# A change to a kernel

A Trainium2 kernel in Tile for eight cores. Each change is traced through the code before it is run; then its result is given, and at the end why.

## The inputs

From the reference program:

~~~python
kernel_name = 'mk_cond_resid_d1_seqx_r2_7e819d'
_drawn_inputs = setup_float32
def setup_float32(seed: int=0):
    np.random.seed(seed)
    _w = jnp.asarray
    def _rec_inputs():
        import jax
        import jax.numpy as jnp
        _rk = jax.random.key(0)
        x = -0.000125 + 0.9999 * jax.random.normal(jax.random.fold_in(_rk, 1), (8, 512, 512), jnp.float32)
        _lenS = 512 - jax.random.randint(jax.random.fold_in(_rk, 7), (8,), 0, max(1, 512 // 4) + 1, jnp.int32)
        _lenS2 = 512 - jax.random.randint(jax.random.fold_in(_rk, 8), (8,), 0, max(1, 512 // 4) + 1, jnp.int32)
        cond_1024 = -0.00493535 + 1.00056 * jax.random.normal(jax.random.fold_in(_rk, 11), (8, 512), jnp.float32)
        return (x, cond_1024)
    x, cond_1024 = _rec_inputs()
    def _L0_cond_setup():
        import jax, jax.numpy as jnp
        import numpy as np
        import math
        N, T, D, H = (64, 256, 512, 512)
        def lstm_forward(x, h0, Wx, Wh, b):
            Hd = h0.shape[1]
            xW = jnp.einsum('ntd,dg->ntg', x, Wx) + b
            c0 = jnp.zeros_like(h0)
            def step(carry, xw_t):
                prev_h, prev_c = carry
                a = xw_t + prev_h @ Wh
                i = jax.nn.sigmoid(a[:, :Hd])
                f = jax.nn.sigmoid(a[:, Hd:2 * Hd])
                o = jax.nn.sigmoid(a[:, 2 * Hd:3 * Hd])
                g = jnp.tanh(a[:, 3 * Hd:])
                next_c = f * prev_c + i * g
                next_h = o * jnp.tanh(next_c)
                return ((next_h, next_c), next_h)
            (_, _), hs = jax.lax.scan(step, (h0, c0), jnp.swapaxes(xW, 0, 1))
            return jnp.swapaxes(hs, 0, 1)
        key = jax.random.key(0)
        k1, k2, k3, k4 = jax.random.split(key, 4)
        x = jax.random.normal(k1, (N, T, D), dtype=jnp.float32)
        h0 = jax.random.normal(k2, (N, H), dtype=jnp.float32)
        Wx = jax.random.normal(k3, (D, 4 * H), dtype=jnp.float32) / math.sqrt(D)
        Wh = jax.random.normal(k4, (H, 4 * H), dtype=jnp.float32) / math.sqrt(H)
        b = jnp.zeros((4 * H,), dtype=jnp.float32)
        return {'x': x, 'h0': h0, 'Wx': Wx, 'Wh': Wh, 'b': b}
    _L0_cond_all = _L0_cond_setup()
    _L0_cond_in = {k: v for k, v in _L0_cond_all.items() if k in ('Wx', 'Wh', 'b')}
    del _L0_cond_all
    return {'x': x, 'cond_1024': cond_1024, 'L0_cond_Wx': _L0_cond_in['Wx'], 'L0_cond_Wh': _L0_cond_in['Wh'], 'L0_cond_b': _L0_cond_in['b']}
def setup_float32(seed=0):
    import zlib
    import numpy as np
    out = dict(_drawn_inputs(seed))
    spreads = {'L0_cond_b': (0.0, 0.1)}
    factors = {}
    for name, (base, spread) in spreads.items():
        noise = np.random.default_rng([zlib.crc32(name.encode()), seed]).standard_normal(out[name].shape)
        drawn = base * np.exp(spread * noise) if base else spread * noise
        out[name] = jnp.asarray(drawn.astype(out[name].dtype))
    for name, factor in factors.items():
        out[name] = (out[name] * factor).astype(out[name].dtype)
    return out
def setup_inputs():
    return {k: jnp.asarray(v).astype(jnp.bfloat16) for k, v in setup_float32(0).items()}
~~~

## The kernel

This version passes the check below.

~~~python
import concourse.bass as bass
import concourse.tile as tile
from concourse import mybir
from concourse.masks import make_identity
BF = mybir.dt.bfloat16
F32 = mybir.dt.float32
I32 = mybir.dt.int32
AF = mybir.ActivationFunctionType
OP = mybir.AluOpType
AX = mybir.AxisListType
ET = mybir.EngineType
N, T, D, H = 8, 512, 512, 512
W = 20
L = 8
S = 8
C = S * N
NJ = 11
PC = NJ * N
THR = 2.0 ** -6
def input_shard_spec():
    return {}
def kernel(tc, ins, outs):
    nc = tc.nc
    x, cond, Wx, Wh, b = (ins[k] for k in ("x", "cond_1024", "L0_cond_Wx", "L0_cond_Wh", "L0_cond_b"))
    out = outs[0]
    pid = nc.partition_id()
    def wcol(t):
        g, r = divmod(t, 8)
        gate, m = divmod(r, 2)
        return gate * 512 + (g * 2 + m) * 128
    with (
        tc.sbuf_pool(name="const", bufs=1) as const,
        tc.sbuf_pool(name="work", bufs=2) as work,
        tc.psum_pool(name="pg", bufs=2) as pg,
        tc.psum_pool(name="pp", bufs=2) as pp,
    ):
        wx = [const.tile([128, 2048], BF, name=f"wx{k}") for k in range(4)]
        wh = [const.tile([128, 2048], BF, name=f"wh{k}") for k in range(4)]
        xN = [const.tile([PC, D], BF, name=f"xN{f}") for f in range(8)]
        xT = [const.tile([128, 4, PC], BF, name=f"xT{f}") for f in range(8)]
        xw = [const.tile([128, 16, PC], BF, name=f"xw{f}") for f in range(8)]
        rows = [(16 + 64) if f >= 4 else PC for f in range(8)]
        own = x[:, bass.ds(pid * 64, 64), :].rearrange("n (j f) d -> f j n d", f=8)
        hoff = ((pid + 7) % 8) * 64 + 44
        halo = x[:, bass.ds(hoff, 20), :]
        def load_x(f, eng):
            nh = 3 if f < 4 else 2
            src = halo[:, f : f + 8 * (nh - 1) + 1 : 8, :].rearrange("n j d -> j n d")
            eng.dma_start(out=xN[f][0 : nh * 8, :], in_=src)
            eng.dma_start(out=xN[f][nh * 8 : nh * 8 + 64, :], in_=own[(f + 4) % 8])
        load_x(0, nc.sync)
        brow = const.tile([16, 128], BF, name="brow")
        bv = b[:].rearrange("(q g m p) -> g q m p", q=4, g=2, m=2)
        for g in range(2):
            nc.scalar.dma_start(out=brow[g * 8 : g * 8 + 8, :], in_=bv[g])
        for k in range(4):
            (nc.scalar if k % 2 else nc.sync).dma_start(out=wx[k][:], in_=Wx[k * 128 : k * 128 + 128, :])
        load_x(1, nc.sync)
        crow = const.tile([8, 512], BF, name="crow")
        nc.scalar.dma_start(out=crow[:], in_=cond[:, :])
        for k in range(4):
            (nc.scalar if k % 2 else nc.sync).dma_start(out=wh[k][:], in_=Wh[k * 128 : k * 128 + 128, :])
        for f in range(2, 8):
            load_x(f, nc.sync)
        zid = const.tile([128, 256], BF, name="zid")
        nc.gpsimd.memset(zid[:], 0.0)
        nc.gpsimd.affine_select(out=zid[:, 0:128], in_=zid[:, 0:128], compare_op=OP.not_equal, fill=1.0,
                                base=0, pattern=[[-1, 128]], channel_multiplier=1)
        ident = zid[:, 0:128]
        selO = []
        for a in (2, 3):
            t = const.tile([128, 128], BF, name=f"selO{a}")
            nc.gpsimd.memset(t[:], 0.0)
            nc.gpsimd.tensor_copy(t[:, 64:128], zid[:, a * 8 : a * 8 + 64])
            selO.append(t)
        tab = const.tile([128, 3, 8], F32, name="tab")
        nc.gpsimd.memset(tab[:], 0.0)
        nc.gpsimd.memset(tab[:, 0, 0:1], -30000.0)
        nc.gpsimd.memset(tab[:, 1, 0:1], 1.0)
        nc.gpsimd.memset(tab[:, 2, 0:7], 1.0)
        msk = const.tile([128, 3, 1], F32, name="msk")
        nc.vector.tensor_copy(msk[:], tab[:, :, bass.ds(pid, 1)])
        mneg, m0, mk = msk[:, 0, :], msk[:, 1, :], msk[:, 2, :]
        ptb = pp.tile([128, 4, PC], BF, name="ptr")
        nc.tensor.transpose(ptb[:, 0, 0:16], brow[:], ident[0:16, 0:16])
        bT = const.tile([128, 16], F32, name="bT")
        nc.vector.tensor_copy(bT[:], ptb[:, 0, 0:16])
        bF = []
        for nh in (3, 2):
            t = const.tile([128, 16, PC], BF, name=f"bF{nh}")
            nc.gpsimd.tensor_copy(t[:], bT[:].unsqueeze(2).to_broadcast([128, 16, PC]))
            for g in range(2):
                v = t[:, g * 8 : g * 8 + 2, 0 : nh * 8]
                nc.gpsimd.tensor_scalar(v, v, mneg, None, OP.add)
            bF.append(t)
        ptc = pp.tile([128, 4, PC], BF, name="ptr")
        for k in range(4):
            nc.tensor.transpose(ptc[:, k, 0:8], crow[:, k * 128 : k * 128 + 128], ident[0:8, 0:8])
        h0T = const.tile([128, 4, 8], BF, name="h0T")
        nc.vector.tensor_copy(h0T[:], ptc[:, :, 0:8])
        def precompute(f):
            r = rows[f]
            pt = pp.tile([128, 4, PC], BF, name="ptr")
            for k in range(4):
                nc.tensor.transpose(pt[:, k, 0:r], xN[f][0:r, k * 128 : k * 128 + 128], ident[0:r, 0:r])
            nc.vector.tensor_copy(xT[f][:, :, 0:r], pt[:, :, 0:r])
            for q in range(4):
                ps = pp.tile([128, 4, PC], F32, name="pre")
                for u in range(4):
                    o = wcol(q * 4 + u)
                    for k in range(4):
                        nc.tensor.matmul(ps[:, u, 0:r], wx[k][:, o : o + 128], xT[f][:, k, 0:r],
                                         start=(k == 0), stop=(k == 3))
                nc.vector.tensor_tensor(xw[f][:, q * 4 : q * 4 + 4, 0:r], ps[:, :, 0:r],
                                        bF[0 if f < 4 else 1][:, q * 4 : q * 4 + 4, 0:r], OP.add)
        def inject_h0():
            ps = pp.tile([128, 16, 8], F32, name="pre")
            for t in range(16):
                o = wcol(t)
                for k in range(4):
                    nc.tensor.matmul(ps[:, t, :], wh[k][:, o : o + 128], h0T[:, k, :], start=(k == 0), stop=(k == 3))
            v = xw[W % 8][:, :, (W // 8) * 8 : (W // 8) * 8 + 8]
            nc.vector.scalar_tensor_tensor(v, ps[:], m0, v, OP.mult, OP.add)
        c = [[const.tile([128, 2 * C], F32, name=f"c{g}_{i}") for g in range(2)] for i in range(2)]
        snap_h = const.tile([128, 4, C], BF, name="snap_h")
        snap_c = const.tile([128, 4, C], F32, name="snap_c")
        snd = const.tile([128, 2, 4, 8], F32, name="snd")
        rcv = const.tile([128, 9, 64], F32, name="rcv")
        nxt = const.tile([128, 2, 32], F32, name="nxt")
        hist = [const.tile([128, 4, 2, C], BF, name=f"hist{i}") for i in range(4)]
        ysb = [const.tile([128, 512], BF, name=f"y{i}") for i in range(4)]
        every = [const.tile([128, 8, 512], BF, name=f"every{i}") for i in range(4)]
        flg = const.tile([128, 1], F32, name="flg")
        flgs = const.tile([128, 8], F32, name="flgs")
        dif = const.tile([128, 2, 4, C], F32, name="dif")
        with tc.collective(replica_groups=[list(range(8))],
                           shared_outs=[rcv[:], flgs[:]] + [e[:] for e in every], sems=6) as cc:
            hprev = None
            for k in range(W + L):
                f, a = k % 8, k // 8
                if k < 8:
                    if k == 0:
                        precompute(0)
                if k + 1 < 8:
                    precompute(k + 1)
                if k == 3:
                    inject_h0()
                ps = [pg.tile([128, 8, C], F32, name=f"ps{g}") for g in range(2)]
                for g in range(2):
                    nc.tensor.matmul(ps[g][:], ident, xw[f][:, g * 8 : g * 8 + 8, a * 8 : a * 8 + C],
                                     start=True, stop=(k == 0), skip_group_check=True)
                if k > 0:
                    for hh in range(2):
                        for g in range(2):
                            for kk in (2 * hh, 2 * hh + 1):
                                for t in range(8):
                                    o = wcol(g * 8 + t)
                                    nc.tensor.matmul(ps[g][:, t, :], wh[kk][:, o : o + 128], hprev(kk),
                                                     start=False, stop=(kk == 3), skip_group_check=True)
                if k < W:
                    if k == W - 1:
                        ht = snap_h
                    else:
                        ht = work.tile([128, 4, C], BF, name="h")
                    hcur = lambda kk, ht=ht: ht[:, kk, :]
                    hgrp = lambda g, ht=ht: ht[:, 2 * g : 2 * g + 2, :]
                else:
                    i, par = divmod(k - W, 2)
                    ht = hist[i]
                    hcur = lambda kk, ht=ht, par=par: ht[:, kk, par, :]
                    hgrp = lambda g, ht=ht, par=par: ht[:, 2 * g : 2 * g + 2, par, :]
                for g in range(2):
                    gs = work.tile([128, 8, C], BF, name=f"gs{g}")
                    nc.scalar.activation(gs[:, 0:6, :], ps[g][:, 0:6, :], AF.Sigmoid)
                    nc.scalar.activation(gs[:, 6:8, :], ps[g][:, 6:8, :], AF.Tanh)
                    cn = c[k % 2][g]
                    cnv = cn[:].rearrange("p (m c) -> p m c", m=2)
                    if k == 0:
                        nc.vector.tensor_tensor(cnv, gs[:, 0:2, :], gs[:, 6:8, :], OP.mult)
                    else:
                        co = c[(k + 1) % 2][g][:].rearrange("p (m c) -> p m c", m=2)
                        fc = work.tile([128, 2, C], F32, name=f"fc{g}")
                        ig = work.tile([128, 2, C], BF, name=f"ig{g}")
                        nc.vector.tensor_tensor(fc[:], gs[:, 2:4, :], co, OP.mult)
                        nc.vector.tensor_tensor(ig[:], gs[:, 0:2, :], gs[:, 6:8, :], OP.mult)
                        nc.vector.tensor_tensor(cnv, fc[:], ig[:], OP.add)
                    th = work.tile([128, 2, C], BF, name=f"th{g}")
                    nc.scalar.activation(th[:], cnv, AF.Tanh)
                    nc.vector.tensor_tensor(hgrp(g), gs[:, 4:6, :], th[:], OP.mult)
                    if k == W - 1:
                        nc.gpsimd.tensor_copy(snap_c[:, 2 * g : 2 * g + 2, :], cnv)
                hprev = hcur
                if k == W - 1:
                    nc.gpsimd.tensor_copy(snd[:, 0], snap_h[:, :, 0:8])
                    nc.gpsimd.tensor_copy(snd[:, 1], snap_c[:, :, 0:8])
                    inc = cc.remote_dma_broadcast_einops(rcv[:, 0:8, :], snd[:].rearrange("p a b c -> p (a b c)"),
                                                         remote_sem=cc.sems[4], repeat="R p f -> S p R f")
                    cc.wait_inc(cc.sems[4], inc, acquire=[rcv[:]])
                    nc.gpsimd.memset(rcv[:, 8, :], 0.0)
                    nc.gpsimd.tensor_scalar(nxt[:], rcv[:, bass.ds(pid + 1, 1), :], mk, None, OP.mult)
                if k >= W and (k - W) % 2 == 1:
                    i = (k - W) // 2
                    fe, ae = (k - 1) % 8, (k - 1) // 8
                    fo, ao = k % 8, k // 8
                    yp = pp.tile([128, 512], F32, name="pre")
                    nc.tensor.matmul(yp[:], zid[0 : rows[fe], ae * 8 : ae * 8 + 128], xN[fe][0 : rows[fe], :],
                                     start=True, stop=False, skip_group_check=True)
                    nc.tensor.matmul(yp[:], selO[ao - 2][0 : rows[fo], :], xN[fo][0 : rows[fo], :],
                                     start=False, stop=False, skip_group_check=True)
                    for kk in range(4):
                        nc.tensor.matmul(yp[:, kk * 128 : kk * 128 + 128],
                                         hist[i][:, kk].rearrange("p a c -> p (a c)"), ident,
                                         start=False, stop=(kk == 3), skip_group_check=True)
                    nc.vector.tensor_copy(ysb[i][:], yp[:])
                    inc = cc.remote_dma_broadcast_einops(every[i][:], ysb[i][:], remote_sem=cc.sems[i],
                                                         repeat="R p f -> S p R f")
                    cc.wait_inc(cc.sems[i], inc, acquire=[every[i][:]])
                    for par in range(2):
                        o = out[:, :, :].rearrange("n (r s k) d -> k s n r d", r=8, s=8)[2 * i + par]
                        for s in range(8):
                            p0 = par * 64 + s * 8
                            (nc.sync if s % 2 else nc.scalar).dma_start(out=o[s], in_=every[i][p0 : p0 + 8, :, :])
            fin_h = hist[3]
            last = (W + L - 1) % 2
            for g in range(2):
                cl = c[last][g][:].rearrange("p (m c) -> p m c", m=2)
                ms = slice(2 * g, 2 * g + 2)
                nc.vector.tensor_tensor(dif[:, 0, ms, 0:56], fin_h[:, ms, 1, 0:56], snap_h[:, ms, 8:64], OP.subtract)
                nc.vector.tensor_tensor(dif[:, 1, ms, 0:56], cl[:, :, 0:56], snap_c[:, ms, 8:64], OP.subtract)
                nx = nxt[:].rearrange("p a (m c) -> p a m c", m=4)
                nc.vector.scalar_tensor_tensor(dif[:, 0, ms, 56:64], fin_h[:, ms, 1, 56:64], mk, nx[:, 0, ms, :],
                                               OP.mult, OP.subtract)
                nc.vector.scalar_tensor_tensor(dif[:, 1, ms, 56:64], cl[:, :, 56:64], mk, nx[:, 1, ms, :],
                                               OP.mult, OP.subtract)
            nc.vector.tensor_reduce(flg[:], dif[:].rearrange("p a b c -> p (a b c)"), AX.X, OP.max,
                                    apply_absolute_value=True)
            inc = cc.remote_dma_broadcast_einops(flgs[:], flg[:], remote_sem=cc.sems[5], repeat="R p f -> S p (R f)")
            cc.wait_inc(cc.sems[5], inc, acquire=[flgs[:]])
        ind = const.tile([128, 8], BF, name="ind")
        ones = const.tile([128, 1], BF, name="ones")
        nc.vector.memset(ones[:], 1.0)
        nc.vector.tensor_scalar(ind[:], flgs[:], THR, None, OP.is_gt)
        pf = pp.tile([1, 8], F32, name="pre")
        nc.tensor.matmul(pf[:], ones[:], ind[:], start=True, stop=True)
        cnt = const.tile([1, 1], I32, name="cnt")
        cntf = const.tile([1, 1], F32, name="cntf")
        nc.vector.tensor_reduce(cntf[:], pf[:], AX.X, OP.add)
        nc.vector.tensor_copy(cnt[:], cntf[:])
~~~

## The check

Each version is built for the chip and then run in the instruction-level simulator with its race detector on. The run must end, and the outputs must be finite and agree with the reference within bounds. A version can fail by a data race, a semaphore race, a deadlock, NaN or inf, wrong values, a read of memory that it has not written, or a refusal by the build. The simulator fills memory that was never written with NaN and refuses most reads of bytes that still belong to an earlier tile. Tile gives a tile its slot at its first write; tiles of one tag take their slots in the order in which the code first writes them, while other ready work may be reordered; a deadlock over slots is found when the kernel is built.

## Change 1, to the kernel above

~~~diff
--- before.py
+++ after.py
@@ -1,7 +1,6 @@
 import concourse.bass as bass
 import concourse.tile as tile
 from concourse import mybir
-from concourse.masks import make_identity
 BF = mybir.dt.bfloat16
 F32 = mybir.dt.float32
 I32 = mybir.dt.int32
@@ -10,13 +9,14 @@
 AX = mybir.AxisListType
 ET = mybir.EngineType
 N, T, D, H = 8, 512, 512, 512
-W = 20
-L = 8
-S = 8
-C = S * N
-NJ = 11
-PC = NJ * N
+W = 18
+L = 11
+S = 45
+K = W + L
+NJ = 47
+GROUPS = ((0,), (1,), (2, 3))
 THR = 2.0 ** -6
+assert K - 1 + L * (S - 1) == T
 def input_shard_spec():
     return {}
 def kernel(tc, ins, outs):
@@ -24,225 +24,199 @@
     x, cond, Wx, Wh, b = (ins[k] for k in ("x", "cond_1024", "L0_cond_Wx", "L0_cond_Wh", "L0_cond_b"))
     out = outs[0]
     pid = nc.partition_id()
-    def wcol(t):
-        g, r = divmod(t, 8)
-        gate, m = divmod(r, 2)
-        return gate * 512 + (g * 2 + m) * 128
     with (
         tc.sbuf_pool(name="const", bufs=1) as const,
         tc.sbuf_pool(name="work", bufs=2) as work,
-        tc.psum_pool(name="pg", bufs=2) as pg,
+        tc.psum_pool(name="pg", bufs=1) as pg,
+        tc.psum_pool(name="pt", bufs=1) as ptp,
         tc.psum_pool(name="pp", bufs=2) as pp,
     ):
-        wx = [const.tile([128, 2048], BF, name=f"wx{k}") for k in range(4)]
+        wx = [const.tile([128, 4, 512], BF, name=f"wx{q}") for q in range(4)]
         wh = [const.tile([128, 2048], BF, name=f"wh{k}") for k in range(4)]
-        xN = [const.tile([PC, D], BF, name=f"xN{f}") for f in range(8)]
-        xT = [const.tile([128, 4, PC], BF, name=f"xT{f}") for f in range(8)]
-        xw = [const.tile([128, 16, PC], BF, name=f"xw{f}") for f in range(8)]
-        rows = [(16 + 64) if f >= 4 else PC for f in range(8)]
-        own = x[:, bass.ds(pid * 64, 64), :].rearrange("n (j f) d -> f j n d", f=8)
-        hoff = ((pid + 7) % 8) * 64 + 44
-        halo = x[:, bass.ds(hoff, 20), :]
-        def load_x(f, eng):
-            nh = 3 if f < 4 else 2
-            src = halo[:, f : f + 8 * (nh - 1) + 1 : 8, :].rearrange("n j d -> j n d")
-            eng.dma_start(out=xN[f][0 : nh * 8, :], in_=src)
-            eng.dma_start(out=xN[f][nh * 8 : nh * 8 + 64, :], in_=own[(f + 4) % 8])
-        load_x(0, nc.sync)
+        xa = const.tile([NJ, 1, D], BF, name="xa")
+        xb = const.tile([NJ, 10, D], BF, name="xb")
+        xe = const.tile([W - 1, D], BF, name="xe")
+        xT = [const.tile([128, 4, NJ], BF, name=f"xT{f}") for f in range(L)]
+        xw = [const.tile([128, 16, NJ], BF, name=f"xw{f}") for f in range(L)]
+        def xn(f):
+            return xa[:, 0, :] if f == 10 else xb[:, f, :]
+        def nrow(f):
+            return 47 if f <= 5 else 46
+        xs = x[bass.ds(pid, 1), :, :].rearrange("o t d -> (o t) d")
+        xv = xs[0:506, :].rearrange("(j f) d -> j f d", f=L)
+        for lo, hi in ((0, 32), (32, 46)):
+            nc.sync.dma_start(out=xa[lo:hi], in_=xv[lo:hi, 10:11, :])
         brow = const.tile([16, 128], BF, name="brow")
-        bv = b[:].rearrange("(q g m p) -> g q m p", q=4, g=2, m=2)
-        for g in range(2):
-            nc.scalar.dma_start(out=brow[g * 8 : g * 8 + 8, :], in_=bv[g])
-        for k in range(4):
-            (nc.scalar if k % 2 else nc.sync).dma_start(out=wx[k][:], in_=Wx[k * 128 : k * 128 + 128, :])
-        load_x(1, nc.sync)
-        crow = const.tile([8, 512], BF, name="crow")
-        nc.scalar.dma_start(out=crow[:], in_=cond[:, :])
+        nc.scalar.dma_start(out=brow[:], in_=b[:].rearrange("(t p) -> t p", p=128))
+        for q in range(4):
+            (nc.scalar if q % 2 else nc.sync).dma_start(
+                out=wx[q][:], in_=Wx[:, q * 512 : q * 512 + 512].rearrange("(k p) c -> p k c", p=128))
+        for lo, hi in ((0, 32), (32, 46)):
+            nc.sync.dma_start(out=xb[lo:hi], in_=xv[lo:hi, 0:10, :])
+        nc.sync.dma_start(out=xb[46:47, 0:6, :], in_=xs[506:512, :].rearrange("(o f) d -> o f d", o=1))
+        crow = const.tile([1, 512], BF, name="crow")
+        nc.scalar.dma_start(out=crow[:], in_=cond[bass.ds(pid, 1), :])
         for k in range(4):
             (nc.scalar if k % 2 else nc.sync).dma_start(out=wh[k][:], in_=Wh[k * 128 : k * 128 + 128, :])
-        for f in range(2, 8):
-            load_x(f, nc.sync)
-        zid = const.tile([128, 256], BF, name="zid")
+        nc.scalar.dma_start(out=xe[:], in_=xs[0 : W - 1, :])
+        zid = const.tile([128, 384], BF, name="zid")
         nc.gpsimd.memset(zid[:], 0.0)
-        nc.gpsimd.affine_select(out=zid[:, 0:128], in_=zid[:, 0:128], compare_op=OP.not_equal, fill=1.0,
+        nc.gpsimd.affine_select(out=zid[:, 128:256], in_=zid[:, 128:256], compare_op=OP.not_equal, fill=1.0,
                                 base=0, pattern=[[-1, 128]], channel_multiplier=1)
-        ident = zid[:, 0:128]
-        selO = []
-        for a in (2, 3):
-            t = const.tile([128, 128], BF, name=f"selO{a}")
+        ident = zid[:, 128:256]
+        nc.gpsimd.memset(xw[10][:, :, 0:1], 0.0)
+        selO = {}
+        for a in (1, 2):
+            t = const.tile([NJ, 2 * S], BF, name=f"selO{a}")
             nc.gpsimd.memset(t[:], 0.0)
-            nc.gpsimd.tensor_copy(t[:, 64:128], zid[:, a * 8 : a * 8 + 64])
-            selO.append(t)
-        tab = const.tile([128, 3, 8], F32, name="tab")
-        nc.gpsimd.memset(tab[:], 0.0)
-        nc.gpsimd.memset(tab[:, 0, 0:1], -30000.0)
-        nc.gpsimd.memset(tab[:, 1, 0:1], 1.0)
-        nc.gpsimd.memset(tab[:, 2, 0:7], 1.0)
-        msk = const.tile([128, 3, 1], F32, name="msk")
-        nc.vector.tensor_copy(msk[:], tab[:, :, bass.ds(pid, 1)])
-        mneg, m0, mk = msk[:, 0, :], msk[:, 1, :], msk[:, 2, :]
-        ptb = pp.tile([128, 4, PC], BF, name="ptr")
+            nc.gpsimd.tensor_copy(t[:, S : 2 * S], zid[0:NJ, 128 + a : 128 + a + S])
+            selO[a] = t
+        ptb = ptp.tile([128, 4, 48], BF, name="ptr")
         nc.tensor.transpose(ptb[:, 0, 0:16], brow[:], ident[0:16, 0:16])
         bT = const.tile([128, 16], F32, name="bT")
         nc.vector.tensor_copy(bT[:], ptb[:, 0, 0:16])
-        bF = []
-        for nh in (3, 2):
-            t = const.tile([128, 16, PC], BF, name=f"bF{nh}")
-            nc.gpsimd.tensor_copy(t[:], bT[:].unsqueeze(2).to_broadcast([128, 16, PC]))
-            for g in range(2):
-                v = t[:, g * 8 : g * 8 + 2, 0 : nh * 8]
-                nc.gpsimd.tensor_scalar(v, v, mneg, None, OP.add)
-            bF.append(t)
-        ptc = pp.tile([128, 4, PC], BF, name="ptr")
-        for k in range(4):
-            nc.tensor.transpose(ptc[:, k, 0:8], crow[:, k * 128 : k * 128 + 128], ident[0:8, 0:8])
-        h0T = const.tile([128, 4, 8], BF, name="h0T")
-        nc.vector.tensor_copy(h0T[:], ptc[:, :, 0:8])
+        def pre_T(f):
+            r = nrow(f)
+            pt = ptp.tile([128, 4, 48], BF, name="ptr")
+            for k in range(4):
+                nc.tensor.transpose(pt[:, k, 0:r], xn(f)[0:r, k * 128 : k * 128 + 128], ident[0:r, 0:r])
+            nc.vector.tensor_copy(xT[f][:, :, 0:r], pt[:, :, 0:r])
+        def pre_mm(f, half):
+            r = nrow(f)
+            c0 = 1 if f == 10 else 0
+            ps = pp.tile([128, 8, NJ], F32, name="pre")
+            for u in range(8):
+                q, m = divmod(half * 8 + u, 4)
+                for k in range(4):
+                    nc.tensor.matmul(ps[:, u, 0:r], wx[q][:, k, m * 128 : m * 128 + 128], xT[f][:, k, 0:r],
+                                     start=(k == 0), stop=(k == 3))
+            return ps, r, c0
+        def pre_ev(f, half, st):
+            ps, r, c0 = st
+            nc.vector.tensor_tensor(xw[f][:, half * 8 : half * 8 + 8, c0 : c0 + r], ps[:, :, 0:r],
+                                    bT[:, half * 8 : half * 8 + 8].unsqueeze(2).to_broadcast([128, 8, r]), OP.add)
         def precompute(f):
-            r = rows[f]
-            pt = pp.tile([128, 4, PC], BF, name="ptr")
-            for k in range(4):
-                nc.tensor.transpose(pt[:, k, 0:r], xN[f][0:r, k * 128 : k * 128 + 128], ident[0:r, 0:r])
-            nc.vector.tensor_copy(xT[f][:, :, 0:r], pt[:, :, 0:r])
-            for q in range(4):
-                ps = pp.tile([128, 4, PC], F32, name="pre")
-                for u in range(4):
-                    o = wcol(q * 4 + u)
-                    for k in range(4):
-                        nc.tensor.matmul(ps[:, u, 0:r], wx[k][:, o : o + 128], xT[f][:, k, 0:r],
-                                         start=(k == 0), stop=(k == 3))
-                nc.vector.tensor_tensor(xw[f][:, q * 4 : q * 4 + 4, 0:r], ps[:, :, 0:r],
-                                        bF[0 if f < 4 else 1][:, q * 4 : q * 4 + 4, 0:r], OP.add)
-        def inject_h0():
-            ps = pp.tile([128, 16, 8], F32, name="pre")
-            for t in range(16):
-                o = wcol(t)
-                for k in range(4):
-                    nc.tensor.matmul(ps[:, t, :], wh[k][:, o : o + 128], h0T[:, k, :], start=(k == 0), stop=(k == 3))
-            v = xw[W % 8][:, :, (W // 8) * 8 : (W // 8) * 8 + 8]
-            nc.vector.scalar_tensor_tensor(v, ps[:], m0, v, OP.mult, OP.add)
-        c = [[const.tile([128, 2 * C], F32, name=f"c{g}_{i}") for g in range(2)] for i in range(2)]
-        snap_h = const.tile([128, 4, C], BF, name="snap_h")
-        snap_c = const.tile([128, 4, C], F32, name="snap_c")
-        snd = const.tile([128, 2, 4, 8], F32, name="snd")
-        rcv = const.tile([128, 9, 64], F32, name="rcv")
-        nxt = const.tile([128, 2, 32], F32, name="nxt")
-        hist = [const.tile([128, 4, 2, C], BF, name=f"hist{i}") for i in range(4)]
-        ysb = [const.tile([128, 512], BF, name=f"y{i}") for i in range(4)]
-        every = [const.tile([128, 8, 512], BF, name=f"every{i}") for i in range(4)]
+            pre_T(f)
+            for half in range(2):
+                pre_ev(f, half, pre_mm(f, half))
+        snap_h = const.tile([128, 4, S], BF, name="snap_h")
+        snap_c = const.tile([128, 4, S], F32, name="snap_c")
+        widths = [2 * S + W - 1] + [2 * S] * 4 + [S]
+        hist = [const.tile([128, 4, w], BF, name=f"hist{i}") for i, w in enumerate(widths)]
+        ysb = [const.tile([w, 512], BF, name=f"y{i}") for i, w in enumerate(widths)]
+        every = [const.tile([w, 8, 512], BF, name=f"every{i}") for i, w in enumerate(widths)]
         flg = const.tile([128, 1], F32, name="flg")
         flgs = const.tile([128, 8], F32, name="flgs")
-        dif = const.tile([128, 2, 4, C], F32, name="dif")
-        with tc.collective(replica_groups=[list(range(8))],
-                           shared_outs=[rcv[:], flgs[:]] + [e[:] for e in every], sems=6) as cc:
-            hprev = None
-            for k in range(W + L):
-                f, a = k % 8, k // 8
-                if k < 8:
-                    if k == 0:
-                        precompute(0)
-                if k + 1 < 8:
-                    precompute(k + 1)
-                if k == 3:
-                    inject_h0()
-                ps = [pg.tile([128, 8, C], F32, name=f"ps{g}") for g in range(2)]
-                for g in range(2):
-                    nc.tensor.matmul(ps[g][:], ident, xw[f][:, g * 8 : g * 8 + 8, a * 8 : a * 8 + C],
-                                     start=True, stop=(k == 0), skip_group_check=True)
+        dif = const.tile([128, 2, 4, S - 1], F32, name="dif")
+        with tc.collective(replica_groups=[list(range(8))], shared_outs=[flgs[:]] + [e[:] for e in every],
+                           sems=7) as cc:
+            order = [10] + list(range(10))
+            for f in order[:4]:
+                precompute(f)
+            ptc = ptp.tile([128, 4, 48], BF, name="ptr")
+            for k in range(4):
+                nc.tensor.transpose(ptc[:, k, 0:1], crow[:, k * 128 : k * 128 + 128], ident[0:1, 0:1])
+            hprev = cprev = None
+            gates = [pg.tile([128, 4, len(ms), S], F32, name=f"ps{g}") for g, ms in enumerate(GROUPS)]
+            for k in range(K):
+                a, f = divmod(k - 1, L)
+                if k == 0:
+                    f, c0 = 10, 0
+                else:
+                    c0 = a + (1 if f == 10 else 0)
+                if 1 <= k < 8:
+                    precompute(order[k + 3])
+                for g, ms in enumerate(GROUPS):
+                    mv = xw[f][:].rearrange("p (q m) c -> p q m c", q=4)[:, :, ms[0] : ms[-1] + 1, c0 : c0 + S]
+                    nc.tensor.matmul(gates[g][:], ident, mv, start=True, stop=(k == 0), skip_group_check=True)
                 if k > 0:
-                    for hh in range(2):
-                        for g in range(2):
-                            for kk in (2 * hh, 2 * hh + 1):
-                                for t in range(8):
-                                    o = wcol(g * 8 + t)
-                                    nc.tensor.matmul(ps[g][:, t, :], wh[kk][:, o : o + 128], hprev(kk),
-                                                     start=False, stop=(kk == 3), skip_group_check=True)
-                if k < W:
-                    if k == W - 1:
-                        ht = snap_h
-                    else:
-                        ht = work.tile([128, 4, C], BF, name="h")
-                    hcur = lambda kk, ht=ht: ht[:, kk, :]
-                    hgrp = lambda g, ht=ht: ht[:, 2 * g : 2 * g + 2, :]
+                    lastk = GROUPS[-1]
+                    blocks = [(m, kk) for kk in range(4) if kk not in lastk for m in range(4)]
+                    blocks += [(m, kk) for m in range(4) for kk in lastk]
+                    gof = {m: (g, i) for g, ms in enumerate(GROUPS) for i, m in enumerate(ms)}
+                    for m, kk in blocks:
+                        g, i = gof[m]
+                        for q in range(4):
+                            o = q * 512 + m * 128
+                            nc.tensor.matmul(gates[g][:, q, i, :], wh[kk][:, o : o + 128], hprev[:, kk, :],
+                                             start=False, stop=(kk == 3), skip_group_check=True)
+                if k < W - 1:
+                    ht = work.tile([128, 4, S], BF, name="h")
+                elif k == W - 1:
+                    ht = snap_h
                 else:
                     i, par = divmod(k - W, 2)
-                    ht = hist[i]
-                    hcur = lambda kk, ht=ht, par=par: ht[:, kk, par, :]
-                    hgrp = lambda g, ht=ht, par=par: ht[:, 2 * g : 2 * g + 2, par, :]
-                for g in range(2):
-                    gs = work.tile([128, 8, C], BF, name=f"gs{g}")
-                    nc.scalar.activation(gs[:, 0:6, :], ps[g][:, 0:6, :], AF.Sigmoid)
-                    nc.scalar.activation(gs[:, 6:8, :], ps[g][:, 6:8, :], AF.Tanh)
-                    cn = c[k % 2][g]
-                    cnv = cn[:].rearrange("p (m c) -> p m c", m=2)
+                    ht = hist[i][:, :, par * S : par * S + S]
+                ct = snap_c if k == W - 1 else work.tile([128, 4, S], F32, name="c")
+                for g, ms in enumerate(GROUPS):
+                    nm = len(ms)
+                    sl = slice(ms[0], ms[-1] + 1)
+                    gs = work.tile([128, 4, nm, S], BF, name=f"gs{g}")
+                    nc.scalar.activation(gs[:, 0:2], gates[g][:, 0:2], AF.Sigmoid)
+                    nc.scalar.activation(gs[:, 3], gates[g][:, 3], AF.Tanh)
+                    nc.scalar.activation(gs[:, 2], gates[g][:, 2], AF.Sigmoid)
                     if k == 0:
-                        nc.vector.tensor_tensor(cnv, gs[:, 0:2, :], gs[:, 6:8, :], OP.mult)
+                        nc.vector.tensor_tensor(ct[:, sl], gs[:, 0], gs[:, 3], OP.mult)
                     else:
-                        co = c[(k + 1) % 2][g][:].rearrange("p (m c) -> p m c", m=2)
-                        fc = work.tile([128, 2, C], F32, name=f"fc{g}")
-                        ig = work.tile([128, 2, C], BF, name=f"ig{g}")
-                        nc.vector.tensor_tensor(fc[:], gs[:, 2:4, :], co, OP.mult)
-                        nc.vector.tensor_tensor(ig[:], gs[:, 0:2, :], gs[:, 6:8, :], OP.mult)
-                        nc.vector.tensor_tensor(cnv, fc[:], ig[:], OP.add)
-                    th = work.tile([128, 2, C], BF, name=f"th{g}")
-                    nc.scalar.activation(th[:], cnv, AF.Tanh)
-                    nc.vector.tensor_tensor(hgrp(g), gs[:, 4:6, :], th[:], OP.mult)
-                    if k == W - 1:
-                        nc.gpsimd.tensor_copy(snap_c[:, 2 * g : 2 * g + 2, :], cnv)
-                hprev = hcur
-                if k == W - 1:
-                    nc.gpsimd.tensor_copy(snd[:, 0], snap_h[:, :, 0:8])
-                    nc.gpsimd.tensor_copy(snd[:, 1], snap_c[:, :, 0:8])
-                    inc = cc.remote_dma_broadcast_einops(rcv[:, 0:8, :], snd[:].rearrange("p a b c -> p (a b c)"),
-                                                         remote_sem=cc.sems[4], repeat="R p f -> S p R f")
-                    cc.wait_inc(cc.sems[4], inc, acquire=[rcv[:]])
-                    nc.gpsimd.memset(rcv[:, 8, :], 0.0)
-                    nc.gpsimd.tensor_scalar(nxt[:], rcv[:, bass.ds(pid + 1, 1), :], mk, None, OP.mult)
-                if k >= W and (k - W) % 2 == 1:
+                        fc = work.tile([128, nm, S], F32, name=f"fc{g}")
+                        ig = work.tile([128, nm, S], BF, name=f"ig{g}")
+                        nc.vector.tensor_tensor(fc[:], gs[:, 1], cprev[:, sl], OP.mult)
+                        nc.vector.tensor_tensor(ig[:], gs[:, 0], gs[:, 3], OP.mult)
+                        nc.vector.tensor_tensor(ct[:, sl], fc[:], ig[:], OP.add)
+                    th = work.tile([128, nm, S], BF, name=f"th{g}")
+                    nc.scalar.activation(th[:], ct[:, sl], AF.Tanh)
+                    nc.vector.tensor_tensor(ht[:, sl], gs[:, 2], th[:], OP.mult)
+                if k == 0:
+                    nc.vector.tensor_copy(ht[:, :, 0:1], ptc[:, :, 0:1])
+                elif k < W:
+                    e0 = 2 * S + k - 1
+                    nc.gpsimd.tensor_copy(hist[0][:, :, e0 : e0 + 1], ht[:, :, 0:1])
+                hprev, cprev = ht, ct
+                if k >= W and ((k - W) % 2 == 1 or k == K - 1):
                     i = (k - W) // 2
-                    fe, ae = (k - 1) % 8, (k - 1) // 8
-                    fo, ao = k % 8, k // 8
-                    yp = pp.tile([128, 512], F32, name="pre")
-                    nc.tensor.matmul(yp[:], zid[0 : rows[fe], ae * 8 : ae * 8 + 128], xN[fe][0 : rows[fe], :],
-                                     start=True, stop=False, skip_group_check=True)
-                    nc.tensor.matmul(yp[:], selO[ao - 2][0 : rows[fo], :], xN[fo][0 : rows[fo], :],
-                                     start=False, stop=False, skip_group_check=True)
+                    w = widths[i]
+                    ks = [W + 2 * i] + ([W + 2 * i + 1] if w > S else [])
+                    yp = pp.tile([w, 512], F32, name="pre")
+                    first = True
+                    for par, kk in enumerate(ks):
+                        aa, ff = divmod(kk - 1, L)
+                        if par == 0:
+                            sel = zid[0 : S + aa, 128 + aa : 128 + aa + min(w, 2 * S)]
+                        else:
+                            sel = selO[aa][0 : S + aa, :]
+                        nc.tensor.matmul(yp[0 : min(w, 2 * S)], sel, xn(ff)[0 : S + aa, :], start=first, stop=False,
+                                         skip_group_check=True)
+                        first = False
+                    if w > 2 * S:
+                        nc.tensor.matmul(yp[:], zid[0 : W - 1, 128 - 2 * S : 128 + W - 1], xe[:], start=False,
+                                         stop=False, skip_group_check=True)
                     for kk in range(4):
-                        nc.tensor.matmul(yp[:, kk * 128 : kk * 128 + 128],
-                                         hist[i][:, kk].rearrange("p a c -> p (a c)"), ident,
+                        nc.tensor.matmul(yp[:, kk * 128 : kk * 128 + 128], hist[i][:, kk, :], ident,
                                          start=False, stop=(kk == 3), skip_group_check=True)
                     nc.vector.tensor_copy(ysb[i][:], yp[:])
                     inc = cc.remote_dma_broadcast_einops(every[i][:], ysb[i][:], remote_sem=cc.sems[i],
                                                          repeat="R p f -> S p R f")
                     cc.wait_inc(cc.sems[i], inc, acquire=[every[i][:]])
-                    for par in range(2):
-                        o = out[:, :, :].rearrange("n (r s k) d -> k s n r d", r=8, s=8)[2 * i + par]
-                        for s in range(8):
-                            p0 = par * 64 + s * 8
-                            (nc.sync if s % 2 else nc.scalar).dma_start(out=o[s], in_=every[i][p0 : p0 + 8, :, :])
-            fin_h = hist[3]
-            last = (W + L - 1) % 2
-            for g in range(2):
-                cl = c[last][g][:].rearrange("p (m c) -> p m c", m=2)
-                ms = slice(2 * g, 2 * g + 2)
-                nc.vector.tensor_tensor(dif[:, 0, ms, 0:56], fin_h[:, ms, 1, 0:56], snap_h[:, ms, 8:64], OP.subtract)
-                nc.vector.tensor_tensor(dif[:, 1, ms, 0:56], cl[:, :, 0:56], snap_c[:, ms, 8:64], OP.subtract)
-                nx = nxt[:].rearrange("p a (m c) -> p a m c", m=4)
-                nc.vector.scalar_tensor_tensor(dif[:, 0, ms, 56:64], fin_h[:, ms, 1, 56:64], mk, nx[:, 0, ms, :],
-                                               OP.mult, OP.subtract)
-                nc.vector.scalar_tensor_tensor(dif[:, 1, ms, 56:64], cl[:, :, 56:64], mk, nx[:, 1, ms, :],
-                                               OP.mult, OP.subtract)
+                    for par, kk in enumerate(ks):
+                        (nc.scalar if par else nc.sync).dma_start(
+                            out=out[:, kk - 1 : kk - 1 + L * (S - 1) + 1 : L, :].rearrange("n j d -> j n d"),
+                            in_=every[i][par * S : par * S + S])
+                    if w > 2 * S:
+                        nc.sync.dma_start(out=out[:, 0 : W - 1, :].rearrange("n j d -> j n d"),
+                                          in_=every[i][2 * S : w])
+            nc.vector.tensor_tensor(dif[:, 1], cprev[:, :, 0 : S - 1], snap_c[:, :, 1:S], OP.subtract)
+            nc.vector.tensor_tensor(dif[:, 0], hprev[:, :, 0 : S - 1], snap_h[:, :, 1:S], OP.subtract)
             nc.vector.tensor_reduce(flg[:], dif[:].rearrange("p a b c -> p (a b c)"), AX.X, OP.max,
                                     apply_absolute_value=True)
-            inc = cc.remote_dma_broadcast_einops(flgs[:], flg[:], remote_sem=cc.sems[5], repeat="R p f -> S p (R f)")
-            cc.wait_inc(cc.sems[5], inc, acquire=[flgs[:]])
+            inc = cc.remote_dma_broadcast_einops(flgs[:], flg[:], remote_sem=cc.sems[6], repeat="R p f -> S p (R f)")
+            cc.wait_inc(cc.sems[6], inc, acquire=[flgs[:]])
         ind = const.tile([128, 8], BF, name="ind")
         ones = const.tile([128, 1], BF, name="ones")
         nc.vector.memset(ones[:], 1.0)
         nc.vector.tensor_scalar(ind[:], flgs[:], THR, None, OP.is_gt)
-        pf = pp.tile([1, 8], F32, name="pre")
+        pf = ptp.tile([1, 8], F32, name="ptr")
         nc.tensor.matmul(pf[:], ones[:], ind[:], start=True, stop=True)
+        cntf = const.tile([1, 1], F32, name="cntf")
         cnt = const.tile([1, 1], I32, name="cnt")
-        cntf = const.tile([1, 1], F32, name="cntf")
         nc.vector.tensor_reduce(cntf[:], pf[:], AX.X, OP.add)
         nc.vector.tensor_copy(cnt[:], cntf[:])
~~~

### Trace

1. Diff, in order.
   - Constants: W=18, L=11, S=45, K=29, NJ=47, three gate groups.
   - Pools: `pg` bufs=1 (`ps0`..`ps2`), `pt` bufs=1 (`ptr`), `pp` bufs=2 (`pre`).
   - Loads: each core takes one batch row into `xa`, `xb`, `xe`. `wx` is split by gate.
   - `zid` has 384 columns with the identity at 128. `selO` has keys 1 and 2. The masks and `rcv` exchange are gone.
   - Precompute makes half tiles [128,8,47]. `xw[10]` is shifted by one column.
   - Step loop: persistent `gates`, h0 copied in after step 0, chain-0 states copied into `hist[0]`.
   - Output: `yp` is [w,512] with w = 107, 90 four times, then 45. Semaphores 0..5 serve outputs and 6 serves the flag.
   - Tail: `dif` is [128,2,4,44], and `pf` uses tag `ptr`.

2. Time indices. Chain s at step k should use t = 11s+k-1, and 28+11·44 = 512 satisfies the assert. At k=0, f=10 and c0=0; column s holds 11(s-1)+10, and column 0 is the memset zero. At k=11, f=10, a=0 and c0=1, so the columns are 1..45. At k=22, c0=2 gives 2..46, and `xw[10]` is written at 0 and 1..46. At k=28, a=2 and f=5 give columns 2..46, with `nrow(5)`=47. For f=6..9 the largest a is 1, giving 1..45 of 46. Every column read is written.

3. Is each `xw[f]` produced before its use? `order[:4]` is 10,0,1,2. Step k=1 adds f=3 and reads 0; k=7 adds f=9 and reads 6; k=8 reads 7. Yes. Rows 46 of `xb` exist for f=0..5 through `xs[506:512]`.

4. h0. Chain 0 at k=0 has all gates 0, so c = 0.5·tanh(0) = 0. Then `ht[:, :, 0:1]` receives `ptc`, transposed from this core's cond row. The odd-count bf16 transpose zeroes one half-word beyond its element. With stride 48 that stays inside the tile and harms no column that is read. For r=47 the spare column is 47, also unread.

5. Slots. `ptr` has one buffer. `ptc` is written after four precomputes and read at k=0, and the next `ptr` writer is coded at k=1. No earlier use waits on a later one. Banks: 3+1+2 = 6 of 8. Largest tiles: `ps2` 4·2·45·4 = 1440 B, `pre` 8·47·4 = 1504 B, `yp` 2048 B. All fit one bank.

6. Gates. The identity matmul writes the whole gate tile with `start=True`, across all 128 partitions, and later matmuls address the same columns. Each group has a separate bank, so there is no cross-clearing. The next step's start write after ACT reads is a tracked dependency on the same tile. Gate order i,f,o,g matches `gs` indices 0,1,2,3. `bT` index t=4q+m matches `divmod(half*8+u, 4)`.

7. State. `h` and `c` have two buffers, with the current and previous step alive. The GpSimd copy touches SBUF only and writes columns 90+k-1 for k=1..17, which are 90..106; `hist[0]` is 107 wide. The other columns come from k=18 and k=19. At k=28, i=5 writes columns 0..44.

8. Selectors. For kk=18, aa=1: `zid[0:46, 129:219]` has its one at m=p-1, so output row m takes x row m+1. For kk=28, aa=2, 47 rows are used. The odd selector places ones at column 45+j for p=j+a; keys 1 and 2 cover kk=19..27. `zid[0:17, 38:145]` has its one at m=90+p, putting x times 0..16 on rows 90..106. The selection arithmetic is right.

9. Does the `yp` group clear what it later accumulates into when w=107? The opening matmul is `yp[0 : min(w, 2 * S)]`, partitions 0..89, `start=first`. The next also covers 0..89. Then `nc.tensor.matmul(yp[:], ... xe[:], start=False` covers 0..106. The Trainium skill's PSUM page says a start clears bits only in the quadrants that the matmul writes, here 0..95, and a matmul without it adds wherever the bit is set. Partitions 96..106 are therefore never cleared by this group.

10. Which bits are set there? The precomputes make 22 `pre` tiles, so the first `yp` is the 23rd and takes the slot of the 21st, f=9 half 0. Its eight u groups each start with `start=True` over 128 partitions. The last, u=7, clears the bank and sets columns 329..374 (r=46). On partitions 96..106 those bits remain, with stale Wx projections underneath. The `xe` matmul adds onto them.

11. Partitions 90..95 lie in the third quadrant. By the same page, the opening matmul sets the bits of all 512 columns for that whole quadrant while leaving unwritten partitions' data alone. The `xe` matmul then adds onto old data there too. With bits kept per element and cleared on written partitions only, columns 329..374 would still be dirty.

12. Does anything clean it? There is no memset of `yp` and no start matmul over 107 rows. The hist matmuls use `start=False`. Rows 90..106 are copied to `ysb[0]`, broadcast, and stored to `out[:, 0:17]`. The stale values are finite sums of order 1, the size of the answer itself. Tile's dependencies order the slots but clear no bits. For w=90 and w=45 the opening matmul covers every row used.

13. Remaining places. Output time slices end at 27+485 = 512. Seven semaphores are used once each. `dif` compares chains 0..43 after L steps with chains 1..44 at the snapshot, both 44 wide. The stores read partitions par·45 onward through DMA.

14. Forecast: the index, slot and semaphore work holds. The fault met is accumulation on uncleared partitions 90..106 of the first output tile, present on every schedule and giving finite wrong values for the first 17 time steps. A simulator that treated the accumulation itself as a stale-tile read would report it differently; wrong values is the likelier form.

Verdict before the run: it gives wrong values (chance of passing: 27 in 100).

### Result

The version read memory that it had not written, or went out of bounds.

~~~text
concourse.bass_interp.WorkerFailure: Worker process crashed during simulation: 1 (exit code 1), 2 (exit code 1), 3 (exit code 1), 4 (exit code 1), 5 (exit code 1), 6 (exit code 1), 7 (exit code 1), 8 (exit code 1)
Worker 1 raised RuntimeError: Attempt to read data for psum tensor pre_3069 (id: 39) accessed memory that's potentially conflicting with
- pre_909 (line 87, id: 25)
- pre_1629 (line 87, id: 37)
~~~

## Trying a fix

Steps 9 to 12 found this fault. `pre_3069` is likely the 107-row `yp`; its `xe` matmul accumulates on partitions 90..106, which the opening matmul skipped and where `pre_909` and `pre_1629` (line 87) left data. The opening matmul must write all `w` rows.

~~~diff
--- before.py
+++ after.py
@@ -182,8 +182,8 @@
                         aa, ff = divmod(kk - 1, L)
                         if par == 0:
-                            sel = zid[0 : S + aa, 128 + aa : 128 + aa + min(w, 2 * S)]
+                            sel = zid[0 : S + aa, 128 + aa : 128 + aa + w]
                         else:
                             sel = selO[aa][0 : S + aa, :]
-                        nc.tensor.matmul(yp[0 : min(w, 2 * S)], sel, xn(ff)[0 : S + aa, :], start=first, stop=False,
+                        nc.tensor.matmul(yp[0 : w if par == 0 else 2 * S], sel, xn(ff)[0 : S + aa, :], start=first, stop=False,
                                          skip_group_check=True)
                         first = False
~~~

The opening matmul now writes all 107 rows with `start=True`; its selector, `zid[0:46, 129:236]`, lies inside 384 columns and is zero past output row 44, so rows 90..106 begin at zero. The widths 90 and 45 are unchanged. No space or count changes. The remaining risk is a second fault hidden behind the crash, such as the shorter warm-up of 18 steps missing the bounds; the traced indices otherwise agree. Chance of passing: 85 in 100.

The patched version passed the check.

The pass confirms that an opening matmul over all 107 rows removes the refused access and that the outputs then agree, though the patched version was not run on a chip. It cures the fault: rows 90..106 start from zero selector columns in the same matmul, with no added instruction, wait or space. The two edits were tested only together, and no part of the change is given up. No other printed place shows the slip.

## Why change 1 failed

The rule comes from the check: most reads of bytes that still belong to an earlier tile are refused, and an accumulating matmul reads its output where it adds. Before the change each output tile's opening matmul used a selector 128 columns wide, so it wrote all 128 rows that later matmuls added to.

By the PSUM skill page a chip would be harmed (not run): rows 90..95 add to stale data on all 512 columns, and rows 96..106 on columns whose bits are still set.

The trace in hindsight. Steps 9 to 12 found the real lines. Step 14 went wrong: it held "wrong values is the likelier form", although the check states that most reads of bytes still belonging to an earlier tile are refused. That refusal comes at the access, before any output can be compared, so the refused read should have ranked above wrong values.

Step 12 also said "The stale values are finite sums of order 1". That was assumed for the whole bank. A `pre` tile of the precompute covers 8·47 = 376 columns, so columns 376..511 of that slot were not written in this kernel before the first `yp`. On rows 90..95 the bits there are set by the opening matmul, so on a chip the `xe` matmul would add to unknown contents, which need not be finite.

The time indices of steps 2 and 8 recount correctly, and the patched version's pass shows no second fault.

To carry over. When matmuls of different output heights share one PSUM group, check that the `start=True` matmul covers every partition that later ones accumulate into, or that the rest of the tile was set to zero before them. If neither holds, the slot is reused and bits are set where the later matmul writes, expect this checker to refuse the stale read before any value comparison.
